# A change to a kernel

A Trainium2 kernel in Tile for eight cores. Each change is traced through the code before it is run; then its result is given, and at the end why.

## The inputs

From the reference program:

~~~python
kernel_name = 'mk_flamingo_gated_d1_seqx_r4_38a899'
~~~

The reference program's inputs, by name, type and shape, before any split over the cores:

~~~text
x: bfloat16 [8, 256, 256]
ctx_512: bfloat16 [8, 256, 128]
g_xattn: bfloat16 [1]
g_ffn: bfloat16 [1]
L0_xattn_Wq: bfloat16 [256, 256]
L0_xattn_bq: bfloat16 [256]
L0_xattn_Wk: bfloat16 [128, 256]
L0_xattn_bk: bfloat16 [256]
L0_xattn_Wv: bfloat16 [128, 256]
L0_xattn_bv: bfloat16 [256]
L0_xattn_Wo: bfloat16 [256, 256]
L0_xattn_bo: bfloat16 [256]
L0_ffn_w1: bfloat16 [8, 256, 704]
L0_ffn_w3: bfloat16 [8, 256, 704]
L0_ffn_w2: bfloat16 [8, 704, 256]
~~~

## The kernel

This version passes the check below.

~~~python
from concourse import bass, mybir
from concourse.libnrt import ArmIdentity, get_dma_mask_from_physical
BF = mybir.dt.bfloat16
F32 = mybir.dt.float32
ALU = mybir.AluOpType
ACT = mybir.ActivationFunctionType
AX = mybir.AxisListType
GROUPS = [list(range(8))]
EIGHT = ("core_a", "core_b", "hbm")
PLACE = {a.logical: a.pa for a in (ArmIdentity(k, n=128) for k in range(128))}
LIMIT = 78.0
EPS_ROOTS = (0.050537109375, 0.00244140625)
def split_mask(mask, n):
    engines = [k for k in range(16) if mask >> k & 1]
    return [sum(1 << k for k in engines[i::n]) for i in range(n)]
def input_shard_spec():
    return {
        "x": (EIGHT, None, None),
        "ctx_512": (EIGHT, None, None),
        "L0_ffn_w1": (EIGHT, None, None),
        "L0_ffn_w3": (EIGHT, None, None),
        "L0_ffn_w2": (EIGHT, None, None),
    }
def kernel(tc, ins, outs):
    nc = tc.nc
    with (
        tc.sbuf_pool(name="const", bufs=1) as cp,
        tc.sbuf_pool(name="work", bufs=2) as wp,
        tc.sbuf_pool(name="pt", bufs=8) as ptp,
        tc.psum_pool(name="ps_s", bufs=2) as pss,
        tc.psum_pool(name="ps_m", bufs=4) as psm,
    ):
        with tc.manual_schedule():
            body(tc, nc, ins, outs[0], cp, wp, ptp, pss, psm)
def body(tc, nc, ins, out, cp, wp, ptp, pss, psm):
    xcr = cp.tile([128, 2, 257], BF, name="xcr")
    rsr = cp.tile([128, 2], F32, name="rsr")
    every = cp.tile([128, 2, 8, 256], BF, name="every")
    safe_all = cp.tile([16, 8, 4], BF, name="safe_all")
    xcr_x = cp.tile([128, 2, 257], BF, name="xcr_x")
    rsr_x = cp.tile([128, 2], F32, name="rsr_x")
    every_x = cp.tile([128, 2, 8, 256], BF, name="every_x")
    brow = cp.tile([128, 2, 16, 32], BF, name="brow")
    nc.vector.memset(brow[:], 0.0)
    ones = cp.tile([128, 256], BF, name="ones")
    nc.vector.memset(ones[:], 1.0)
    zeros = cp.tile([128, 272], BF, name="zeros")
    nc.vector.memset(zeros[:], 0.0)
    wk_pad = cp.tile([128, 16, 32], BF, name="wk_pad")
    nc.vector.memset(wk_pad[:, :, 16:32], 0.0)
    wq_pad = cp.tile([128, 2, 16, 32], BF, name="wq_pad")
    nc.vector.memset(wq_pad[:, :, :, 16:32], 0.0)
    member = cp.tile([128, 4], BF, name="member")
    nc.vector.memset(member[:], 0.0)
    for j in range(4):
        nc.vector.memset(member[32 * j:32 * j + 32, j:j + 1], 1.0)
    bv_row = cp.tile([128, 256], BF, name="bv_row")
    nc.vector.memset(bv_row[:], 0.0)
    wo = cp.tile([128, 3, 256], BF, name="wo")
    nc.vector.memset(wo[:, 2, :], 0.0)
    wo_c = cp.tile([128, 3, 259], BF, name="wo_c")
    nc.vector.memset(wo_c[:, :, 0:2], 0.0)
    wo_sum = cp.tile([128, 3], F32, name="wo_sum")
    wo_mean = cp.tile([128, 3], F32, name="wo_mean")
    xm = cp.tile([128, 2, 259], BF, name="xm")
    for k, root in enumerate(EPS_ROOTS):
        nc.gpsimd.memset(xm[:, :, k:k + 1], root)
    v_aug = cp.tile([128, 2, 16, 17], BF, name="v_aug")
    nc.vector.memset(v_aug[:, :, :, 16:17], 1.0)
    x_sb = cp.tile([128, 2, 256], BF, name="x_sb")
    x_in = ins["x"][0, :, :].rearrange("(p t) d -> t p d", t=2)
    nc.sync.dma_start(out=x_sb[:, 0, :], in_=x_in[0])
    ctx_sb = cp.tile([128, 2, 128], BF, name="ctx_sb")
    nc.scalar.dma_start(out=ctx_sb[:], in_=ins["ctx_512"][0, :, :].rearrange("(p k) c -> p k c", k=2))
    wk_sb = cp.tile([128, 256], BF, name="wk_sb")
    nc.sync.dma_start(out=wk_sb[:], in_=ins["L0_xattn_Wk"][:, :])
    wq_sb = cp.tile([128, 2, 256], BF, name="wq_sb")
    nc.scalar.dma_start(out=wq_sb[:], in_=ins["L0_xattn_Wq"][:, :].rearrange("(k p) c -> p k c", p=128))
    nc.scalar.preload_act_table(ACT.Exp)
    nc.sync.dma_start(out=x_sb[:, 1, :], in_=x_in[1])
    g_sb = cp.tile([128, 2], BF, name="g_sb")
    nc.sync.dma_start(out=g_sb[:, 0:1], in_=ins["g_xattn"][:].unsqueeze(0).partition_broadcast(128))
    nc.sync.dma_start(out=g_sb[:, 1:2], in_=ins["g_ffn"][:].unsqueeze(0).partition_broadcast(128))
    wv_sb = cp.tile([128, 256], BF, name="wv_sb")
    nc.sync.dma_start(out=wv_sb[:], in_=ins["L0_xattn_Wv"][:, :])
    nc.sync.dma_start(out=bv_row[0:1, :], in_=ins["L0_xattn_bv"][:].unsqueeze(0))
    nc.sync.dma_start(out=wo[0:1, 2, :], in_=ins["L0_xattn_bo"][:].unsqueeze(0))
    for k in range(2):
        nc.sync.dma_start(out=wo[:, k, :], in_=ins["L0_xattn_Wo"][k * 128:k * 128 + 128, :])
    w1_sb = cp.tile([128, 2, 768], BF, name="w1_sb")
    w3_sb = cp.tile([128, 2, 768], BF, name="w3_sb")
    w2_sb = cp.tile([128, 6, 256], BF, name="w2_sb")
    nc.sync.dma_start(out=w1_sb[:, :, 0:704], in_=ins["L0_ffn_w1"][0, :, :].rearrange("(k p) f -> p k f", p=128))
    for k in range(2):
        nc.sync.dma_start(out=w3_sb[:, k, 0:704], in_=ins["L0_ffn_w3"][0, k * 128:k * 128 + 128, :])
    nc.sync.dma_start(out=w2_sb[:, 0:5, :], in_=ins["L0_ffn_w2"][0, 0:640, :].rearrange("(k p) f -> p k f", p=128))
    nc.sync.dma_start(out=w2_sb[0:64, 5, :], in_=ins["L0_ffn_w2"][0, 640:704, :])
    mhalf = cp.tile([128, 1], F32, name="mhalf")
    nc.gpsimd.memset(mhalf[:], -0.5)
    for i, b in ((1, "L0_xattn_bk"), (0, "L0_xattn_bq")):
        nc.gpsimd.dma_start(out=brow[0:1, i, :, 0:16], in_=ins[b][:].unsqueeze(0).rearrange("o (h i) -> o h i", i=16))
    ident = cp.tile([128, 128], BF, name="ident")
    nc.gpsimd.affine_select(
        out=ident[:], in_=ones[:, 0:128], compare_op=ALU.is_equal, fill=0.0, base=0,
        pattern=[[-1, 128]], channel_multiplier=1,
    )
    tg = cp.tile([128, 2], F32, name="tg")
    warm = psm.tile([128, 256], F32, name="warm", tag="m")
    def warm_up(n):
        for _ in range(n):
            nc.tensor.matmul(warm[:], lhsT=ones[:, 0:128], rhs=ones[:], start=True, stop=True)
    def turn(src, dst, evac, wide=False):
        n = src.shape[1] // 128
        if wide:
            ps = pss.tile([128, 2048], BF, name="ps_t", tag="s")[:, 0:n * 128].rearrange("p (k c) -> p k c", k=n)
        else:
            ps = psm.tile([128, n, 128], BF, name="ps_t", tag="m")
        for k in range(n):
            nc.tensor.transpose(ps[:, k, :], src[:, k * 128:(k + 1) * 128], ident[:])
        evac(out=dst, in_=ps[:, :, :])
    def power(rs):
        nc.gpsimd.tensor_tensor(out=rs[:], in0=rs[:], in1=mhalf[:], op=ALU.pow)
    def rstd(var, name, eps, engine=nc.gpsimd):
        rs = wp.tile([128, 1], F32, name=name)
        engine.tensor_scalar(out=rs[:], in0=var, scalar1=eps, scalar2=None, op0=ALU.add)
        power(rs)
        return rs
    ctxT = cp.tile([128, 2, 128], BF, name="ctxT")
    kT = cp.tile([128, 4, 256], BF, name="kT")
    km = cp.tile([128, 4], F32, name="km")
    km4 = cp.tile([128, 4, 4], BF, name="km4")
    qTs = [cp.tile([128, 4, 128], BF, name=f"qT{t}") for t in range(2)]
    safes = [cp.tile([128, 1], F32, name=f"safe{g}") for g in range(4)]
    mvs = [cp.tile([128, 2], F32, name=f"mv{t}") for t in range(2)]
    xnTs = [cp.tile([128, 2, 128], BF, name=f"xnT{t}") for t in range(2)]
    wk_l = wk_pad[:].rearrange("p h i -> p (h i)")
    wq_l = wq_pad[:].rearrange("p k h i -> p k (h i)")
    b_l = brow[:].rearrange("p b h i -> p b (h i)")
    V, A = nc.vector.tensor_copy, nc.scalar.copy
    def stats(t):
        st = wp.tile([128, 6], F32, name="st")
        nc.vector.bn_stats(out=st[:], in_=x_sb[:, t, :])
        nc.vector.bn_aggr(out=mvs[t][:], in_=st[:])
    def normed(t, rs, engine=nc.vector):
        xn = wp.tile([128, 256], BF, name="xn")
        engine.tensor_scalar(out=xn[:], in0=x_sb[:, t, :], scalar1=mvs[t][:, 0:1], scalar2=rs[:], op0=ALU.subtract, op1=ALU.mult)
        return xn
    def bias(ps, b, c, n):
        nc.tensor.matmul(ps, lhsT=b_l[:, b, c * 128:(c + 1) * 128], rhs=ones[:, 0:n], start=True, stop=False)
    def idle(ps, n):
        for _ in range(n):
            nc.tensor.matmul(ps, lhsT=zeros[:, 0:128], rhs=ones[:, 0:ps.shape[1]], start=False, stop=False)
    def key(ps, c):
        nc.tensor.matmul(ps, lhsT=wk_l[:, c * 128:(c + 1) * 128], rhs=ctxT[:], start=False, stop=True)
    def query(ps, t, c):
        for k in range(2):
            nc.tensor.matmul(ps, lhsT=wq_l[:, k, c * 128:(c + 1) * 128], rhs=xnTs[t][:, k, :], start=False, stop=(k == 1))
    def bound_keys(c, n, src):
        nc.vector.tensor_reduce(out=km[:, c:c + n], in_=src, axis=AX.X, op=ALU.max, apply_absolute_value=True)
        nc.gpsimd.tensor_tensor(
            out=km4[:, c:c + n, :], in0=km[:, c:c + n].unsqueeze(2).to_broadcast([128, n, 4]),
            in1=member[:].unsqueeze(1).to_broadcast([128, n, 4]), op=ALU.mult,
        )
    def largest(qm, src):
        nc.vector.tensor_reduce(out=qm, in_=src, axis=AX.X, op=ALU.max, apply_absolute_value=True)
    def bound(c2, qm, b_ps):
        for cc in range(2):
            nc.tensor.matmul(
                b_ps[:, 4 * cc:4 * cc + 4], lhsT=qm[:, cc:cc + 1].to_broadcast([128, 128]), rhs=km4[:, 2 * c2 + cc, :],
                start=True, stop=True,
            )
    def judge(g, b_ps, limit):
        ok = wp.tile([128, 8], F32, name="ok")
        nc.vector.tensor_scalar(
            out=ok[:], in0=b_ps, scalar1=limit, scalar2=None, op0=ALU.is_le, op1=ALU.min, accum_out=safes[g][:],
        )
    def rest(ps, n):
        for _ in range(n):
            nc.tensor.matmul(ps, lhsT=zeros[:, 0:128], rhs=zeros[:, 0:ps.free_size()], start=True, stop=True)
    def queries(t, c2):
        ps = psm.tile([128, 264], F32, name="q_ps", tag="m")
        for cc in range(2):
            q = ps[:, cc * 128:cc * 128 + 128]
            bias(q, 0, c2 * 2 + cc, 128)
            query(q, t, c2 * 2 + cc)
        return ps
    def largest_queries(ps):
        qm = wp.tile([128, 2], BF, name="qm")
        largest(qm[:], ps[:, 0:256].rearrange("p (c q) -> p c q", c=2))
        return qm
    def judge_queries(t, c2, ps):
        judge(2 * t + c2, ps[:, 256:264], 4.0 * LIMIT)
    def keep_queries(t, c2, ps, scale=1.0, engine=nc.vector):
        engine.tensor_scalar(
            out=qTs[t][:, c2 * 2:c2 * 2 + 2, :], in0=ps[:, 0:256].rearrange("p (c q) -> p c q", c=2),
            scalar1=scale, scalar2=0.25, op0=ALU.mult, op1=ALU.mult,
        )
    def value_tile():
        return psm.tile([128, 2, 256], F32, name="ps_v", tag="m")
    def values(ps, k):
        nc.tensor.matmul(ps[:, k, :], lhsT=ctxT[:, k, :], rhs=wv_sb[:], start=True, stop=False)
        nc.tensor.matmul(ps[:, k, :], lhsT=ones[:, 0:128], rhs=bv_row[:], start=False, stop=True)
    def keep_values(ps, k):
        nc.vector.tensor_copy(out=v_aug[:, k, :, 0:16], in_=ps[:, k, :].rearrange("p (h i) -> p h i", i=16))
    pts = {}
    o_pss = {}
    ycs = {}
    oTs = {}
    rls = {}
    def scores_in(n, shift=None, between=None):
        t, c2, jp = n // 4, n // 2 % 2, n % 2
        s_ps = pss.tile([128, 2, 2, 2, 128], F32, name="s_ps", tag="s")
        if shift is not None:
            for jj in range(2):
                j = jp * 2 + jj
                for cc in range(2):
                    nc.tensor.matmul(
                        s_ps[:, jj, cc, :, :], lhsT=minus[32 * j:32 * j + 16, :],
                        rhs=shift[32 * j:32 * j + 16, c2 * 2 + cc, :].unsqueeze(1).to_broadcast([16, 2, 128]),
                        start=(cc == 0), stop=False,
                    )
        for cc in range(2):
            if between is not None and cc == 1:
                between()
            for kc in range(2):
                for jj in range(2):
                    j, c = jp * 2 + jj, c2 * 2 + cc
                    nc.tensor.matmul(
                        s_ps[:, jj, cc, kc, :],
                        lhsT=kT[32 * j:32 * j + 16, c, kc * 128:(kc + 1) * 128],
                        rhs=qTs[t][32 * j:32 * j + 16, c, :],
                        start=(shift is None), stop=(shift is None or (cc == 1 and kc == 1)),
                    )
        return s_ps
    def scores_out(n, s_ps, shift=None):
        t, c2 = n // 4, n // 2 % 2
        pt = ptp.tile([128, 2, 2, 2, 128], BF, name="pt")
        if n < 4 and shift is None:
            nc.scalar.activation(out=pt[:], in_=s_ps[:], func=ACT.Exp, scale=safes[n // 2][:])
        else:
            nc.scalar.activation(out=pt[:], in_=s_ps[:], func=ACT.Exp)
        pts[n] = pt
    def scores(n, shift=None):
        scores_out(n, scores_in(n, shift), shift)
    def open_sum(t, c2):
        o_pss[t, c2] = psm.tile([128, 8, 17], F32, name="o_ps", tag="m")[:, :, :]
    def start_sum(t, c2, extra=0):
        if (t, c2) not in o_pss:
            open_sum(t, c2)
        for k in range(1 + extra):
            nc.tensor.matmul(o_pss[t, c2], lhsT=zeros[:, 0:128], rhs=zeros[:, 0:136], start=(k == 0), stop=False)
    def weighted(n, extra=0):
        t, c2, jp = n // 4, n // 2 % 2, n % 2
        o_ps = o_pss[t, c2]
        for _ in range(extra):
            nc.tensor.matmul(o_ps, lhsT=zeros[:, 0:128], rhs=zeros[:, 0:136], start=False, stop=False)
        for jj in range(2):
            for cc in range(2):
                h = cc * 4 + jp * 2 + jj
                for kc in range(2):
                    nc.tensor.matmul(
                        o_ps[:, h, :], lhsT=pts[n][:, jj, cc, kc, :], rhs=v_aug[:, kc, c2 * 8 + h, :],
                        start=False, stop=(jp == 1 and jj == 1 and cc == 1 and kc == 1),
                    )
    ons = {}
    def reciprocals(t, c2):
        if c2 == 0:
            oTs[t] = wp.tile([128, 2, 128], BF, name="oT")
            ons[t] = wp.tile([128, 16, 16], BF, name="on")
        rls[t, c2] = wp.tile([128, 8], F32, name="rl")
        nc.vector.reciprocal(out=rls[t, c2][:], in_=o_pss[t, c2][:, :, 16])
    def divide(t, c2):
        nc.vector.tensor_tensor(
            out=ons[t][:, c2 * 8:c2 * 8 + 8, :], in0=o_pss[t, c2][:, :, 0:16],
            in1=rls[t, c2][:].unsqueeze(2).to_broadcast([128, 8, 16]), op=ALU.mult,
        )
    def turn_o(t, c0, n, wide=False):
        turn(ons[t][:].rearrange("p h i -> p (h i)")[:, c0 * 128:(c0 + n) * 128], oTs[t][:, c0:c0 + n, :], V, wide)
    def turn_half(t, c2, back=None):
        if back is None:
            back = pss.tile([128, 2048], BF, name="back_ps", tag="s")[:, 0:128]
        nc.tensor.transpose(back, ons[t][:, c2 * 8:c2 * 8 + 8, :].rearrange("p h i -> p (h i)"), ident[:])
        nc.vector.tensor_copy(out=oTs[t][:, c2, :], in_=back)
    def sum_wo(k, n):
        nc.vector.tensor_reduce(out=wo_sum[:, k:k + n], in_=wo[:, k:k + n, :], axis=AX.X, op=ALU.add)
    def average_wo(k, n, engine):
        engine.tensor_scalar(
            out=wo_mean[:, k:k + n], in0=wo_sum[:, k:k + n], scalar1=1.0 / 256.0, scalar2=None, op0=ALU.mult,
        )
    def centre_wo(k, engine=nc.vector):
        engine.tensor_scalar(
            out=wo_c[:, k, 2:258], in0=wo[:, k, :], scalar1=wo_mean[:, k:k + 1], scalar2=tg[:, 0:1],
            op0=ALU.subtract, op1=ALU.mult,
        )
    def centred_bias(t):
        ycs[t] = psm.tile([128, 259], F32, name="yc_ps", tag="m")
        nc.tensor.matmul(ycs[t][:], lhsT=ident[:], rhs=xm[:, t, :], start=True, stop=False)
        nc.tensor.matmul(ycs[t][:], lhsT=ones[:, 0:128], rhs=wo_c[:, 2, :], start=False, stop=False)
    def centred(t, c2):
        nc.tensor.matmul(ycs[t][:], lhsT=oTs[t][:, c2, :], rhs=wo_c[:, c2, :], start=False, stop=(c2 == 1))
    def send(src, to, sem):
        return cc_.remote_dma_broadcast_einops(to, src, remote_sem=sem, rearrange="R (S i) d -> S (R i) d")
    def send_xc(t, to, sem):
        xc = wp.tile([128, 257], BF, name="xc")
        nc.scalar.copy(out=xc[:], in_=ycs[t][:, 2:259])
        return send(xc[:], to[:, t, :], sem), xc
    def add_mean(xcm):
        x2 = wp.tile([128, 256], BF, name="x2")
        nc.vector.tensor_tensor(out=x2[:], in0=xcm[:, 0:256], in1=xcm[:, 256:257].to_broadcast([128, 256]), op=ALU.add)
        return x2[:]
    def squares(t):
        sq = wp.tile([128, 258], BF, name="sq")
        rs = wp.tile([128, 1], F32, name="rsf")
        nc.scalar.activation(out=sq[:], in_=ycs[t][:, 0:258], func=ACT.Square, scale=1.0 / 16.0, accum_out=rs[:])
        return rs
    def gate(rs):
        scal = wp.tile([128, 1], F32, name="scal")
        nc.vector.tensor_tensor(out=scal[:], in0=rs, in1=tg[:, 1:2], op=ALU.mult)
        return scal
    def ffn_up(ps, w, xT, lo, hi):
        for f in range(lo, hi):
            for k in range(2):
                nc.tensor.matmul(
                    ps(f), lhsT=w[:, k, f * 128:f * 128 + 128], rhs=xT[:, k, :], start=(k == 0), stop=(k == 1),
                )
    def wide_ps():
        p = pss.tile([128, 1024], F32, name="u_ps", tag="s")
        return lambda f, n=1: p[:, f * 128:(f + n) * 128]
    def part_ps(f0, n0):
        p = psm.tile([128, n0 * 128], F32, name="g_ps", tag="m")
        return lambda f, n=1: p[:, (f - f0) * 128:(f - f0 + n) * 128]
    def turn_ps():
        return psm.tile([128, 2, 128], BF, name="turn_ps", tag="m")
    def ffn_norm(xc, rs):
        xs = wp.tile([128, 256], BF, name="xs")
        nc.vector.tensor_scalar(out=xs[:], in0=xc[:, 0:256], scalar1=rs, scalar2=None, op0=ALU.mult)
        return xs
    def ffn_turn(xs, evac, name):
        ps = turn_ps()
        xT = wp.tile([128, 2, 128], BF, name=name)
        for k in range(2):
            nc.tensor.transpose(ps[:, k, :], xs[:, k * 128:k * 128 + 128], ident[:])
        evac(out=xT[:], in_=ps[:])
        return xT
    def ffn_keep(u_sb, u, f, n, evac):
        evac(out=u_sb[:, f:f + n, :].rearrange("p f c -> p (f c)"), in_=u(f, n))
    def ffn_silu(g, f, n=2):
        sg = wp.tile([128, n * 128], BF, name=f"sg{n}", bufs=4 // n + 1)
        nc.scalar.activation(out=sg[:], in_=g(f, n), func=ACT.Silu)
        return sg
    def ffn_act(hT, sg, u, f, n=2):
        nc.vector.tensor_tensor(out=hT[:, f:f + n, :].rearrange("p f c -> p (f c)"), in0=sg[:], in1=u, op=ALU.mult)
    def ffn_down(f_ps, hT, lo, hi):
        for f in range(lo, hi):
            nc.tensor.matmul(f_ps, lhsT=hT[:, f, :], rhs=w2_sb[:, f, :], start=(f == 0), stop=(f == 5))
    def ffn_out(x2, f_ps, scal):
        res = wp.tile([128, 256], BF, name="res")
        nc.vector.scalar_tensor_tensor(out=res[:], in0=f_ps, scalar=scal[:], in1=x2, op0=ALU.mult, op1=ALU.add)
        return res
    out_t = out[:, :, :].rearrange("b (p t) d -> t p b d", t=2)
    def keep_own(t, res, queue):
        queue.dma_start(out=out_t[t][0:16].rearrange("i b d -> b i d"), in_=res[:])
    def send_home(t, res, sems):
        for arm in tc.SwitchCoreId([mybir.EngineType.Pool, mybir.EngineType.SP], n=128):
            me = arm.logical % 8
            first = arm.logical - me
            home = PLACE[first]
            assert all(PLACE[first + r].die_id == home.die_id for r in range(4))
            if me > 0:
                sem = sems[0] if me < 4 else sems[-1]
                cc_.remote_dma_fused([
                    bass.RemoteDMATransfer(
                        dma_engine_mask=mask,
                        srcs=[res[b * 16:(b + 1) * 16, :]],
                        dsts=[bass.Dst(every[me * 16:(me + 1) * 16, t, b, :], rid=arm.pa.rid, pnc=home.pnc, write_sem=sem.sem)],
                    )
                    for b, mask in enumerate(split_mask(get_dma_mask_from_physical(arm.pa.phys, home.phys), 8))
                ])
            else:
                for sem, lo, hi, stores in (
                    (sems[0], 1, 4, ((1, 4),)), (sems[1], 4, 8, ((4, 6), (6, 8))),
                ):
                    cc_.wait_inc(sem, sum(
                        get_dma_mask_from_physical(PLACE[first + r].phys, home.phys).bit_count() for r in range(lo, hi)
                    ), acquire=[every[lo * 16:hi * 16, t, :, :]])
                    for a, b in stores:
                        nc.sync.dma_start(out=out_t[t][a * 16:b * 16], in_=every[a * 16:b * 16, t, :, :])
    warm_up(8)
    stats(0)
    rs0 = rstd(mvs[0][:, 1:2], "rs", 1e-5, nc.vector)
    turn(ctx_sb[:].rearrange("p k c -> p (k c)"), ctxT[:], A)
    nc.vector.tensor_copy(out=wk_pad[:, :, 0:16], in_=wk_sb[:].rearrange("p (h i) -> p h i", i=16))
    k0 = [pss.tile([128, 1024], F32, name="k0_ps", tag="s") for c in range(2)]
    for c in range(2):
        bias(k0[c][:, 0:256], 1, c, 256)
    nc.gpsimd.tensor_copy(out=wq_pad[:, :, :, 0:16], in_=wq_sb[:].rearrange("p k (h i) -> p k h i", i=16))
    for c in range(2):
        key(k0[c][:, 0:256], c)
        nc.scalar.copy(out=kT[:, c, :], in_=k0[c][:, 0:256])
    xn0 = normed(0, rs0)
    stats(1)
    rs1 = rstd(mvs[1][:, 1:2], "rs", 1e-5)
    turn(xn0[:], xnTs[0][:], V)
    q00 = [psm.tile([128, 128], F32, name="q00_ps", tag="m") for c in range(2)]
    twin = psm.tile([128, 264], F32, name="twin_ps", tag="m")
    bias(twin[:, 0:128], 0, 0, 128)
    for c in range(2):
        bias(q00[c][:], 0, c, 128)
    query(twin[:, 0:128], 0, 0)
    bias(twin[:, 128:256], 0, 1, 128)
    query(twin[:, 128:256], 0, 1)
    for c in range(2):
        query(q00[c][:], 0, c)
    bound_keys(0, 2, kT[:, 0:2, :])
    qm00 = largest_queries(twin)
    nc.scalar.activation(out=tg[:], in_=g_sb[:], func=ACT.Tanh)
    for c in range(2):
        nc.scalar.mul(out=qTs[0][:, c, :], in_=q00[c][:], mul=0.25)
    with tc.collective(replica_groups=GROUPS, shared_outs=[xcr[:], rsr[:], every[:], safe_all[:]], sems=9) as cc_:
        k1 = psm.tile([128, 2, 256], F32, name="k1_ps", tag="m")
        for c in range(2):
            bias(k1[:, c, :], 1, c + 2, 256)
            key(k1[:, c, :], c + 2)
        nc.scalar.copy(out=kT[:, 2:4, :], in_=k1[:])
        bound(0, qm00, twin[:, 256:264])
        s0 = scores_in(0)
        xn1 = normed(1, rs1)
        judge(0, twin[:, 256:264], 4.0 * LIMIT)
        scores_out(0, s0)
        turn(xn1[:], xnTs[1][:], V)
        q01 = queries(0, 1)
        scores(1)
        bound_keys(2, 2, kT[:, 2:4, :])
        keep_queries(0, 1, q01)
        qm01 = largest_queries(q01)
        q10 = queries(1, 0)
        qm10 = largest_queries(q10)
        s2 = scores_in(2)
        bound(1, qm01, q01[:, 256:264])
        judge_queries(0, 1, q01)
        scores_out(2, s2)
        v_ps = value_tile()
        values(v_ps, 0)
        bound(0, qm10, q10[:, 256:264])
        judge_queries(1, 0, q10)
        keep_queries(1, 0, q10, safes[2][:])
        values(v_ps, 1)
        for k in range(2):
            keep_values(v_ps, k)
        for t in range(2):
            nc.gpsimd.tensor_scalar(out=xm[:, t, 2:258], in0=x_sb[:, t, :], scalar1=mvs[t][:, 0:1], scalar2=None, op0=ALU.subtract)
            nc.gpsimd.tensor_copy(out=xm[:, t, 258:259], in_=mvs[t][:, 0:1])
        nc.gpsimd.memset(w2_sb[64:128, 5, :], 0.0)
        for w in (w1_sb, w3_sb):
            nc.gpsimd.memset(w[:, :, 704:768], 0.0)
        scores(3)
        open_sum(0, 0)
        q11 = queries(1, 1)
        qm11 = largest_queries(q11)
        sum_wo(0, 2)
        average_wo(0, 2, nc.gpsimd)
        centre_wo(0, nc.gpsimd)
        rest(o_pss[0, 0], 4)
        scores(4)
        start_sum(0, 0, 2)
        weighted(0)
        bound(1, qm11, q11[:, 256:264])
        judge_queries(1, 1, q11)
        keep_queries(1, 1, q11, safes[3][:])
        sum_wo(2, 1)
        scores(5)
        weighted(1)
        start_sum(0, 1)
        weighted(2)
        reciprocals(0, 0)
        average_wo(2, 1, nc.vector)
        divide(0, 0)
        centre_wo(2)
        scores(6)
        weighted(3)
        back = psm.tile([128, 2, 128], BF, name="ps_t", tag="m")
        reciprocals(0, 1)
        divide(0, 1)
        turn_half(0, 0, back[:, 0, :])
        centre_wo(1)
        scores(7)
        nc.gpsimd.tensor_tensor(
            out=wo_c[:, :, 258], in0=wo_mean[:], in1=tg[:, 0:1].to_broadcast([128, 3]), op=ALU.mult,
        )
        safe4 = cp.tile([128, 4], BF, name="safe4")
        for g in range(4):
            nc.gpsimd.tensor_copy(out=safe4[:, g:g + 1], in_=safes[g][:])
        isafe = cc_.remote_dma_broadcast_einops(safe_all[:], safe4[0:16, :], remote_sem=cc_.sems[2], repeat="R p f -> S p R f")
        centred_bias(0)
        turn_half(0, 1, back[:, 1, :])
        centred(0, 0)
        start_sum(1, 0)
        weighted(4)
        start_sum(1, 1)
        centred(0, 1)
        weighted(5)
        reciprocals(1, 0)
        divide(1, 0)
        weighted(6)
        weighted(7)
        ia, xcA = send_xc(0, xcr, cc_.sems[0])
        rsA = squares(0)
        power(rsA)
        ra = send(rsA[:], rsr[:, 0:1], cc_.sems[7])
        reciprocals(1, 1)
        divide(1, 1)
        centred_bias(1)
        idle(ycs[1][:, 0:128], 1)
        turn_half(1, 0)
        nc.scalar.preload_act_table(ACT.Silu)
        turn_half(1, 1)
        cc_.wait_inc(cc_.sems[0], ia, acquire=[xcr[:, 0, :]])
        xTA = ffn_turn(xcr[:, 0, :], V, "xT")
        centred(1, 0)
        centred(1, 1)
        cc_.wait_inc(cc_.sems[7], ra, acquire=[rsr[:, 0:1]])
        xsA = ffn_norm(xcr[:, 0, :], rsr[:, 0:1])
        ja, xcB = send_xc(1, xcr, cc_.sems[1])
        rsB = squares(1)
        power(rsB)
        rb = send(rsB[:], rsr[:, 1:2], cc_.sems[8])
        cc_.wait_inc(cc_.sems[2], isafe, acquire=[safe_all[:]])
        unsafe = cp.tile([1, 1], mybir.dt.int32, name="unsafe")
        least = cp.tile([1, 1], F32, name="least")
        nc.vector.tensor_reduce(out=least[:], in_=safe_all[0:1, :, :].rearrange("p r f -> p (r f)"), axis=AX.X, op=ALU.min)
        nc.vector.tensor_scalar(out=unsafe[:], in0=least[:], scalar1=0.5, scalar2=None, op0=ALU.is_lt)
        uA, uB = wide_ps(), wide_ps()
        ffn_up(uA, w3_sb, xTA, 0, 3)
        xsTA = ffn_turn(xsA[:], V, "xsT")
        ffn_up(uA, w3_sb, xTA, 3, 6)
        gA = {f: part_ps(f, 2) for f in (0, 2, 4)}
        sgA, sgB = {}, {}
        hTA = wp.tile([128, 6, 128], BF, name="hT")
        hTB = wp.tile([128, 6, 128], BF, name="hT")
        for f in (0, 2, 4):
            ffn_up(gA[f], w1_sb, xsTA, f, f + 2)
            sgA[f] = ffn_silu(gA[f], f)
            if f == 0:
                cc_.wait_inc(cc_.sems[1], ja, acquire=[xcr[:, 1, :]])
                xTB = ffn_turn(xcr[:, 1, :], V, "xT")
        cc_.wait_inc(cc_.sems[8], rb, acquire=[rsr[:, 1:2]])
        xsB = ffn_norm(xcr[:, 1, :], rsr[:, 1:2])
        fA = psm.tile([128, 256], F32, name="f_ps", tag="m")[:]
        ffn_up(uB, w3_sb, xTB, 0, 4)
        xsTB = ffn_turn(xsB[:], A, "xsT")
        ffn_up(uB, w3_sb, xTB, 4, 6)
        for f in (0, 2):
            ffn_act(hTA, sgA[f], uA(f, 2), f)
        u_sb = wp.tile([128, 6, 128], BF, name="u_sb")
        for f in (0, 2):
            ffn_keep(u_sb, uB, f, 2, A)
        ffn_act(hTA, sgA[4], uA(4, 2), 4)
        x2A, x2B = (add_mean(xcr[:, t, :]) for t in range(2))
        scalA, scalB = gate(rsr[:, 0:1]), gate(rsr[:, 1:2])
        gB = {f: part_ps(f, 2) for f in (0, 2)}
        gB4 = wide_ps()
        ffn_down(fA, hTA, 0, 3)
        ffn_up(gB[0], w1_sb, xsTB, 0, 2)
        sgB[0] = ffn_silu(gB[0], 0)
        ffn_keep(u_sb, uB, 4, 2, A)
        keptB = lambda f, n: u_sb[:, f:f + n, :].rearrange("p f c -> p (f c)")
        ffn_act(hTB, sgB[0], keptB(0, 2), 0)
        ffn_up(gB[2], w1_sb, xsTB, 2, 4)
        ffn_down(fA, hTA, 3, 6)
        sgB[2] = ffn_silu(gB[2], 2)
        ffn_up(lambda f: gB4(f - 4), w1_sb, xsTB, 4, 6)
        for f in (4, 5):
            sgB[f] = ffn_silu(gB4, f - 4, 1)
        for sent in (xcA, xcB, rsA, rsB, safe4):
            nc.gpsimd.memset(sent[0:1, 0:1], 0.0)
        resA = ffn_out(x2A, fA, scalA)
        keep_own(0, resA, nc.sync)
        send_home(0, resA, cc_.sems[3:5])
        fB = wide_ps()(0, 2)
        for f, n in ((0, 2), (2, 2), (4, 1), (5, 1)):
            if f > 0:
                ffn_act(hTB, sgB[f], keptB(f, n), f, n)
            ffn_down(fB, hTB, f, f + n)
        resB = ffn_out(x2B, fB, scalB)
        send_home(1, resB, cc_.sems[5:7])
        keep_own(1, resB, nc.gpsimd)
    _, (flag,) = nc.values_load_multi_w_load_instructions(
        unsafe[:],
        engines=[mybir.EngineType.PE, mybir.EngineType.Activation, mybir.EngineType.DVE, mybir.EngineType.Pool, mybir.EngineType.SP],
        min_val=0, max_val=1,
    )
    with tc.If(flag > 0):
        with tc.collective(replica_groups=GROUPS, shared_outs=[xcr_x[:], rsr_x[:], every_x[:]], sems=4) as cc_:
            minus = cp.tile([128, 128], BF, name="minus")
            nc.vector.memset(minus[:], -1.0)
            for c2 in range(2):
                keep_queries(1, c2, queries(1, c2))
            incs = []
            for t in range(2):
                mrep = wp.tile([128, 2, 2, 2, 2, 32], BF, name="mrep")
                nc.vector.memset(mrep[:], 0.0)
                for c2 in range(2):
                    for jp in range(2):
                        s_ps = pss.tile([128, 2, 2, 256], F32, name="sq_ps", tag="s")
                        for jj in range(2):
                            j = jp * 2 + jj
                            for cc in range(2):
                                nc.tensor.matmul(
                                    s_ps[:, jj, cc, :], lhsT=qTs[t][32 * j:32 * j + 16, c2 * 2 + cc, :],
                                    rhs=kT[32 * j:32 * j + 16, c2 * 2 + cc, :], start=True, stop=True,
                                )
                        m = wp.tile([128, 2, 2], F32, name="m")
                        nc.vector.tensor_reduce(out=m[:], in_=s_ps[:], axis=AX.X, op=ALU.max)
                        for cc in range(2):
                            nc.vector.tensor_scalar(
                                out=mrep[:, c2, cc, jp, :, 0:16], in0=m[:, :, cc].unsqueeze(2).to_broadcast([128, 2, 16]),
                                scalar1=1.0 / 16.0, scalar2=None, op0=ALU.mult,
                            )
                mT = wp.tile([128, 4, 128], BF, name="mT")
                turn(mrep[:].rearrange("p a b c d i -> p (a b c d i)"), mT[:], V)
                for c2 in range(2):
                    open_sum(t, c2)
                for n in range(4 * t, 4 * t + 4):
                    scores(n, mT)
                    if n % 2 == 0:
                        start_sum(t, n // 2 % 2)
                    weighted(n)
                for c2 in range(2):
                    reciprocals(t, c2)
                    divide(t, c2)
                turn_o(t, 0, 2)
                centred_bias(t)
                for c2 in range(2):
                    centred(t, c2)
                inc = send_xc(t, xcr_x, cc_.sems[t])[0]
                rs = squares(t)
                power(rs)
                incs.append(inc + send(rs[:], rsr_x[:, t:t + 1], cc_.sems[t]))
            for t in range(2):
                cc_.wait_inc(cc_.sems[t], incs[t], acquire=[xcr_x[:, t, :], rsr_x[:, t:t + 1]])
                scal = gate(rsr_x[:, t:t + 1])
                xT = ffn_turn(xcr_x[:, t, :], V, "xT")
                xsT = ffn_turn(ffn_norm(xcr_x[:, t, :], rsr_x[:, t:t + 1])[:], V, "xsT")
                hT = wp.tile([128, 6, 128], BF, name="hT")
                f_ps = psm.tile([128, 256], F32, name="f_ps", tag="m")[:]
                g, u = wide_ps(), wide_ps()
                ffn_up(g, w1_sb, xsT, 0, 6)
                ffn_up(u, w3_sb, xT, 0, 6)
                for f in (0, 2, 4):
                    ffn_act(hT, ffn_silu(g, f), u(f, 2), f)
                    ffn_down(f_ps, hT, f, f + 2)
                res = ffn_out(add_mean(xcr_x[:, t, :]), f_ps, scal)
                inc = cc_.remote_dma_broadcast_einops(
                    every_x[:, t, :, :], res[:], remote_sem=cc_.sems[2 + t], repeat="R (b i) d -> S (R i) b d", sizes={"b": 8},
                )
                cc_.wait_inc(cc_.sems[2 + t], inc, acquire=[every_x[:, t, :, :]])
                nc.scalar.dma_start(out=out_t[t], in_=every_x[:, t, :, :])
~~~

## The check

Each version is built for the chip and then run in the instruction-level simulator with its race detector on. The run must end, and the outputs must be finite and agree with the reference within bounds. A version can fail by a data race, a semaphore race, a deadlock, NaN or inf, wrong values, a read of memory that it has not written, or a refusal by the build. The simulator fills memory that was never written with NaN and refuses most reads of bytes that still belong to an earlier tile. Tile gives a tile its slot at its first write; tiles of one tag take their slots in the order in which the code first writes them, while other ready work may be reordered; a deadlock over slots is found when the kernel is built.

## Change 1, to the kernel above

~~~diff
--- before.py
+++ after.py
@@ -281,8 +281,15 @@
             back = pss.tile([128, 2048], BF, name="back_ps", tag="s")[:, 0:128]
         nc.tensor.transpose(back, ons[t][:, c2 * 8:c2 * 8 + 8, :].rearrange("p h i -> p (h i)"), ident[:])
         nc.vector.tensor_copy(out=oTs[t][:, c2, :], in_=back)
-    def sum_wo(k, n):
-        nc.vector.tensor_reduce(out=wo_sum[:, k:k + n], in_=wo[:, k:k + n, :], axis=AX.X, op=ALU.add)
+    def fold_wo():
+        src = wo
+        for n in (128, 64, 32):
+            half = wp.tile([128, 3, n], F32, name=f"half{n}", bufs=1)
+            nc.gpsimd.tensor_tensor(out=half[:], in0=src[:, :, 0:n], in1=src[:, :, n:2 * n], op=ALU.add)
+            src = half
+        return src
+    def sum_wo(half):
+        nc.vector.tensor_reduce(out=wo_sum[:], in_=half[:], axis=AX.X, op=ALU.add)
     def average_wo(k, n, engine):
         engine.tensor_scalar(
             out=wo_mean[:, k:k + n], in0=wo_sum[:, k:k + n], scalar1=1.0 / 256.0, scalar2=None, op0=ALU.mult,
@@ -300,9 +307,9 @@
         nc.tensor.matmul(ycs[t][:], lhsT=oTs[t][:, c2, :], rhs=wo_c[:, c2, :], start=False, stop=(c2 == 1))
     def send(src, to, sem):
         return cc_.remote_dma_broadcast_einops(to, src, remote_sem=sem, rearrange="R (S i) d -> S (R i) d")
-    def send_xc(t, to, sem):
+    def send_xc(t, to, sem, evac):
         xc = wp.tile([128, 257], BF, name="xc")
-        nc.scalar.copy(out=xc[:], in_=ycs[t][:, 2:259])
+        evac(out=xc[:], in_=ycs[t][:, 2:259])
         return send(xc[:], to[:, t, :], sem), xc
     def add_mean(xcm):
         x2 = wp.tile([128, 256], BF, name="x2")
@@ -430,7 +437,11 @@
         turn(xn1[:], xnTs[1][:], V)
         q01 = queries(0, 1)
         scores(1)
+        for t in range(2):
+            nc.gpsimd.tensor_scalar(out=xm[:, t, 2:258], in0=x_sb[:, t, :], scalar1=mvs[t][:, 0:1], scalar2=None, op0=ALU.subtract)
+            nc.gpsimd.tensor_copy(out=xm[:, t, 258:259], in_=mvs[t][:, 0:1])
         bound_keys(2, 2, kT[:, 2:4, :])
+        half = fold_wo()
         keep_queries(0, 1, q01)
         qm01 = largest_queries(q01)
         q10 = queries(1, 0)
@@ -447,9 +458,6 @@
         values(v_ps, 1)
         for k in range(2):
             keep_values(v_ps, k)
-        for t in range(2):
-            nc.gpsimd.tensor_scalar(out=xm[:, t, 2:258], in0=x_sb[:, t, :], scalar1=mvs[t][:, 0:1], scalar2=None, op0=ALU.subtract)
-            nc.gpsimd.tensor_copy(out=xm[:, t, 258:259], in_=mvs[t][:, 0:1])
         nc.gpsimd.memset(w2_sb[64:128, 5, :], 0.0)
         for w in (w1_sb, w3_sb):
             nc.gpsimd.memset(w[:, :, 704:768], 0.0)
@@ -457,53 +465,50 @@
         open_sum(0, 0)
         q11 = queries(1, 1)
         qm11 = largest_queries(q11)
-        sum_wo(0, 2)
-        average_wo(0, 2, nc.gpsimd)
-        centre_wo(0, nc.gpsimd)
+        sum_wo(half)
+        average_wo(0, 3, nc.gpsimd)
+        nc.gpsimd.tensor_tensor(
+            out=wo_c[:, :, 258], in0=wo_mean[:], in1=tg[:, 0:1].to_broadcast([128, 3]), op=ALU.mult,
+        )
+        for k in range(2):
+            centre_wo(k, nc.gpsimd)
         rest(o_pss[0, 0], 4)
         scores(4)
-        start_sum(0, 0, 2)
+        start_sum(0, 0)
         weighted(0)
         bound(1, qm11, q11[:, 256:264])
         judge_queries(1, 1, q11)
         keep_queries(1, 1, q11, safes[3][:])
-        sum_wo(2, 1)
+        weighted(1)
         scores(5)
-        weighted(1)
         start_sum(0, 1)
         weighted(2)
         reciprocals(0, 0)
-        average_wo(2, 1, nc.vector)
         divide(0, 0)
-        centre_wo(2)
+        weighted(3)
         scores(6)
-        weighted(3)
         back = psm.tile([128, 2, 128], BF, name="ps_t", tag="m")
         reciprocals(0, 1)
+        turn_half(0, 0, back[:, 0, :])
         divide(0, 1)
-        turn_half(0, 0, back[:, 0, :])
-        centre_wo(1)
-        scores(7)
-        nc.gpsimd.tensor_tensor(
-            out=wo_c[:, :, 258], in0=wo_mean[:], in1=tg[:, 0:1].to_broadcast([128, 3]), op=ALU.mult,
-        )
+        centre_wo(2)
+        centred_bias(0)
+        scores_out(7, scores_in(7, None, lambda: turn_half(0, 1, back[:, 1, :])))
         safe4 = cp.tile([128, 4], BF, name="safe4")
         for g in range(4):
             nc.gpsimd.tensor_copy(out=safe4[:, g:g + 1], in_=safes[g][:])
         isafe = cc_.remote_dma_broadcast_einops(safe_all[:], safe4[0:16, :], remote_sem=cc_.sems[2], repeat="R p f -> S p R f")
-        centred_bias(0)
-        turn_half(0, 1, back[:, 1, :])
-        centred(0, 0)
-        start_sum(1, 0)
+        for c2 in range(2):
+            centred(0, c2)
+        ia, xcA = send_xc(0, xcr, cc_.sems[0], V)
+        start_sum(1, 0, 1)
         weighted(4)
-        start_sum(1, 1)
-        centred(0, 1)
+        start_sum(1, 1, 1)
         weighted(5)
         reciprocals(1, 0)
         divide(1, 0)
         weighted(6)
         weighted(7)
-        ia, xcA = send_xc(0, xcr, cc_.sems[0])
         rsA = squares(0)
         power(rsA)
         ra = send(rsA[:], rsr[:, 0:1], cc_.sems[7])
@@ -520,7 +525,7 @@
         centred(1, 1)
         cc_.wait_inc(cc_.sems[7], ra, acquire=[rsr[:, 0:1]])
         xsA = ffn_norm(xcr[:, 0, :], rsr[:, 0:1])
-        ja, xcB = send_xc(1, xcr, cc_.sems[1])
+        ja, xcB = send_xc(1, xcr, cc_.sems[1], A)
         rsB = squares(1)
         power(rsB)
         rb = send(rsB[:], rsr[:, 1:2], cc_.sems[8])
@@ -565,8 +570,8 @@
         ffn_keep(u_sb, uB, 4, 2, A)
         keptB = lambda f, n: u_sb[:, f:f + n, :].rearrange("p f c -> p (f c)")
         ffn_act(hTB, sgB[0], keptB(0, 2), 0)
+        ffn_down(fA, hTA, 3, 6)
         ffn_up(gB[2], w1_sb, xsTB, 2, 4)
-        ffn_down(fA, hTA, 3, 6)
         sgB[2] = ffn_silu(gB[2], 2)
         ffn_up(lambda f: gB4(f - 4), w1_sb, xsTB, 4, 6)
         for f in (4, 5):
@@ -632,7 +637,7 @@
                 centred_bias(t)
                 for c2 in range(2):
                     centred(t, c2)
-                inc = send_xc(t, xcr_x, cc_.sems[t])[0]
+                inc = send_xc(t, xcr_x, cc_.sems[t], A)[0]
                 rs = squares(t)
                 power(rs)
                 incs.append(inc + send(rs[:], rsr_x[:, t:t + 1], cc_.sems[t]))
~~~

### Trace

1. Hunks in order.
   - `sum_wo` now reduces a folded tile. `fold_wo` is new and uses SBUF tags half128, half64 and half32, one slot each.
   - `send_xc` takes `evac`.
   - The `xm` loop moves up, and `half = fold_wo()` follows `bound_keys(2, ...)`.
   - `average_wo(0, 3)`, the column 258 product and `centre_wo(0)`, `centre_wo(1)` now go to GpSimd in one place.
   - `start_sum(0, 0)` loses its two extras. `weighted(1)` and `weighted(3)` move before `scores(5)` and `scores(6)`.
   - `turn_half(0, 0)` precedes `divide(0, 1)`. `centred_bias(0)` precedes score 7, and `turn_half(0, 1)` runs inside `scores_in(7)`.
   - `centred(0, 1)` and `send_xc(0, ..., V)` move before `start_sum(1, 0, 1)`, and both (1, c2) sums gain one extra.
   - The second send and the fallback pass `A`. `ffn_down(fA, hTA, 3, 6)` moves before `ffn_up(gB[2])`.

2. Fold arithmetic. Trip n=128 adds `wo[:, :, 0:128]` and `wo[:, :, 128:256]` into [128,3,128]. Trip n=64 adds columns 0:64 and 64:128 of half128. Trip n=32 adds 0:32 and 32:64 of half64. The returned tile is [128,3,32], and its X reduction gives [128,3], the shape of `wo_sum`. Each of the 256 columns is counted once, so 1/256 still yields the mean. All intermediates are F32, so no low-precision accumulation arises. The extra space is 1536+768+384 = 2688 bytes per partition, in a kernel whose largest tiles are 8 KiB and 16 KiB in all for `pt`.

3. Does the fold read unwritten bytes of `wo`? Slices 0 and 1 are filled by the two DMAs of `L0_xattn_Wo`. Slice 2 gets `nc.vector.memset(wo[:, 2, :], 0.0)` and then row 0 by DMA. All come earlier in the code, and Tile puts the waits on the GpSimd reads. GpSimd touches only SBUF here, which matters because the Trainium skill's PSUM page bars it from PSUM. Every partition is read by the core that wrote it in the previous trip, and Tile's dependency tracking covers the chain besides.

4. The removed `sum_wo(2, 1)` and `average_wo(2, 1)`: who now writes `wo_mean[:, 2]`? `average_wo(0, 3, nc.gpsimd)` writes columns 0 to 2 from a fully written `wo_sum`. The column 258 product then reads all three, with `tg` written before the collective. No call with the old `sum_wo` signature remains in either branch.

5. The full row `wo_c[:, 2, :]` is read by `centred_bias(0)`. Columns 0:2 come from the initial memset, 2:258 from `centre_wo(2)` on VectorE just above, and 258 from the product now placed much earlier. Rows 0 and 1 come from the GpSimd loop, ahead of `centred(0, c2)`. All 259 columns are written in each case.

6. The moved `xm` reads `x_sb` and `mvs[0]`, `mvs[1]`. `stats(0)` and `stats(1)` both ran before the collective. Columns 0 and 1 were set by the `EPS_ROOTS` memsets. Column 258 is copied right after 2:258, so `xm` is complete well before `centred_bias(0)`.

7. Can GpSimd and VectorE block each other around the fold? GpSimd goes xm, km4 product, three adds, memsets, average. The km4 product waits for the `km` reduction, earlier on VectorE. VectorE's `sum_wo(half)` comes after `qm11` and waits for the third add, which waits for DMAs, the early VectorE memset of `wo[:, 2, :]` and earlier GpSimd work. The average then waits for `sum_wo`. The edges run forward in code order, so no cycle forms.

8. PSUM tag "m", four slots, by first write: v_ps, q11, o(0,0) at `rest`, o(0,1), back, yc0, o(1,0), o(1,1), yc1. That sequence is the same as before the change.
   - With v_ps, q11, o(0,0) and o(0,1) holding slots, `back` can take the slot of v_ps after `keep_values`.
   - yc0 takes that of q11 after `keep_queries(1, 1)`.
   - o(1,0) follows `divide(0, 0)`, and o(1,1) follows `divide(0, 1)`.
   - yc1 follows the copy in `turn_half(0, 1)`.
   Each release stands in the code before the write that needs it.

9. The interleaved piece on TensorE: weighted(3), scores 6, transpose of half 0, yc0 bias, half of scores 7, transpose of half 1, rest of scores 7. VectorE: `reciprocals(0, 1)`, copy of half 0, `divide(0, 1)`, `centre_wo(2)`, copy of half 1. The first transpose needs `divide(0, 0)`, already issued. The yc0 bias needs `centre_wo(2)`, which stands behind the copy of half 0 on VectorE, whose transpose is earlier on TensorE. The second transpose needs `divide(0, 1)`, before `centre_wo(2)`. There is no loop of waits.

10. Does `turn_half(0, 0)` ahead of `divide(0, 1)` read unset data? It reads `ons[0]` heads 0 to 7, written by `divide(0, 0)`. `divide(0, 1)` writes heads 8 to 15. `oTs[0]` was created in `reciprocals(0, 0)`.

11. Accumulation bits. The Trainium skill's PSUM page says a start clears the bits of its whole bank. yc0 stays open while score 7, the back transpose and the (1, c2) sums start. Each of those tiles has its own bank, so yc0's bits survive to `centred(0, 1)` with `stop`. In `s_ps`, score 7 uses start on every product of a single contraction, so a cleared bit loses nothing. The two transposes share `back`'s bank, but transposes overwrite. The copy of half 0 reading that bank is ordered against the second transpose by Tile's bank tracking.

12. Extras: `start_sum(1, 0, 1)` runs k=0 with start and k=1 adding zero times zero, both on 136 columns. Dropping two from (0, 0) leaves the k=0 start. Values are unchanged.

13. `weighted(1)` and `weighted(3)` read `pts[1]` and `pts[3]`, made by `scores(1)` and `scores(3)` earlier. Tag "s" keeps its order: scores 6 waits for an earlier exp only.

14. `send_xc(0, ..., V)`: `tensor_copy` from one PSUM input to bf16 SBUF is legal. `squares(0)` on ScalarE reads the same bank, and Tile serialises the same-bank pair. Sends keep the order isafe, ia, ra, ja, rb, with unchanged semaphores 2, 0, 7, 1, 8 and unchanged counts. The copy waits for `centred(0, 1)`, whose operands come from earlier VectorE and GpSimd work.

15. `ffn_down(fA, hTA, 3, 6)` needs `hTA[:, 3:6]`. Index 3 comes from the f=2 act, 4 and 5 from `ffn_act(hTA, sgA[4], ...)`, all issued before `gB[0]`. First writes stay fA, gB[0], gB[2], and fA closes at f=5 in its own bank.

16. Weighing: the riskiest new access is `centred_bias(0)` on TensorE ahead of score 7, as it could have met an incomplete `wo_c[:, 2, :]` or a wait cycle. The column 258 product and `centre_wo(2)`, both placed above it, close it. No fault was found, so the forecast is a pass.

Verdict before the run: it passes the check (chance of passing: 91 in 100).

### Result

The version passed the check.

## Why change 1 passed

A near version read memory that it had not written, or went out of bounds:

~~~text
concourse.bass_interp.WorkerFailure: Worker process crashed during simulation: 1 (exit code 1), 2 (exit code 1), 3 (exit code 1), 4 (exit code 1), 5 (exit code 1), 6 (exit code 1), 7 (exit code 1), 8 (exit code 1)
Worker 1 raised RuntimeError: Attempt to read data for sbuf tensor wo_c_138 (id: 21) accessed memory that's partially uninitialized
(The other workers' errors are in this exception's `raised`, and on stderr.)
~~~

From that version to this one:

~~~diff
--- before.py
+++ after.py
@@ -468,4 +468,7 @@
         sum_wo(half)
         average_wo(0, 3, nc.gpsimd)
+        nc.gpsimd.tensor_tensor(
+            out=wo_c[:, :, 258], in0=wo_mean[:], in1=tg[:, 0:1].to_broadcast([128, 3]), op=ALU.mult,
+        )
         for k in range(2):
             centre_wo(k, nc.gpsimd)
@@ -492,7 +495,4 @@
         centred_bias(0)
         scores_out(7, scores_in(7, None, lambda: turn_half(0, 1, back[:, 1, :])))
-        nc.gpsimd.tensor_tensor(
-            out=wo_c[:, :, 258], in0=wo_mean[:], in1=tg[:, 0:1].to_broadcast([128, 3]), op=ALU.mult,
-        )
         safe4 = cp.tile([128, 4], BF, name="safe4")
         for g in range(4):
~~~

The change moves `centred_bias(0)` above score 7. Its matmul `rhs=wo_c[:, 2, :]` reads all 259 columns of that slice. Three writers fill them: the memset of `wo_c[:, :, 0:2]`, `centre_wo(2)` for 2:258, and the GpSimd product `out=wo_c[:, :, 258]`.

The near version had the first two in place but left the product after `scores_out(7, ...)`, behind `centred_bias(0)`. A read traced before the write gets no dependency on it, so the matmul met an unwritten column. The message names `wo_c_138` as "partially uninitialized"; it does not name the instruction, but the two versions differ only in where the product stands, and in the near version `centred_bias(0)` is the only reader of `wo_c` ahead of the product, so its matmul is the reader.

In this version the product follows `average_wo(0, 3, nc.gpsimd)`, which has filled all three columns of `wo_mean`. It precedes every read of `wo_c` in `centred_bias` and `centred`. In the kernel before the change the product also came late, after `scores(7)`, but `centred_bias(0)` came later still.

The deciding rule, every byte written before it is read, is stated by the check and shown by the message.

On a chip. No chip run of this version is shown, and a pass in the simulator leaves that open.

The trace in hindsight. The forecast was right. Step 5 decided it: it split the 259 columns of `wo_c[:, 2, :]` among their writers and found column 258 "now placed much earlier"; step 16 named the same access as the riskiest. One sentence of step 11 is false, without effect: yc0 does not stay open while the (1, c2) sums start, since both `centred(0, c2)` now precede `start_sum(1, 0, 1)` and the second closes yc0 with `stop`. Recounted: the fold adds 1536 + 768 + 384 = 2688 bytes, and the "m" order v_ps, q11, o(0,0), o(0,1), back, yc0, o(1,0), o(1,1), yc1 is the same in both versions. The run settles steps 7 to 9: no cycle of waits and no slot deadlock in the build or the simulator. It also settles the bank sharing in step 11 as far as the simulator checks it.

To carry over. When a matmul that reads a whole row is moved earlier, list the writer of every column, the odd last one included, and check that each is traced before the read.
